# A change to a kernel

A Trainium2 kernel in raw Bass. Each change is traced through the code before it is run; then its result is given, and at the end why.

## The inputs

From the reference program:

~~~python
kernel_name = 'mk_xattn_ffn_d1_seqx_r4_8e1ab7'
~~~

The reference program's inputs, by name, type and shape:

~~~text
x: float32 [64, 256, 256]
ctx_1024: float32 [64, 120, 256]
L0_xattn_Wq: float32 [256, 256]
L0_xattn_bq: float32 [256]
L0_xattn_Wk: float32 [256, 256]
L0_xattn_bk: float32 [256]
L0_xattn_Wv: float32 [256, 256]
L0_xattn_bv: float32 [256]
L0_xattn_ln_gamma: float32 [256]
L0_xattn_ln_beta: float32 [256]
L0_ffn_gate_w: float32 [16, 256]
L0_ffn_expert_w: float32 [16, 256, 256]
L0_ffn_expert_b: float32 [16, 256]
~~~

## The kernel

This version passes the check below. Parts that the changes do not touch are left out, as marked.

~~~python
from contextlib import ExitStack
import concourse.bass as bass
from concourse import mybir
F32 = mybir.dt.float32
F32R = mybir.dt.float32r
BF16 = mybir.dt.bfloat16
I32 = mybir.dt.int32
U32 = mybir.dt.uint32
ALU = mybir.AluOpType
ACT = mybir.ActivationFunctionType
AX_X = mybir.AxisListType.X
P = 128
NB, S, D = 64, 256, 256
SC = 120
NH = 16
E = 16
NT = S // P
KC = D // P
TOK = NB * S
SCALE = (D // NH) ** -0.5
EPS = 1e-5
W0_COL, W1_COL, S_COL, ID_COL, POS_COL, RANK_COL, E0_COL, E1_COL = range(D, D + 8)
ROW = D + 8
FULL = D + ROW
BINS = E // 2
REGION = TOK + P
MIDDLES = BINS * REGION
TILES = TOK // P + BINS
SPARE = (BINS + 1) * REGION
ROWS = SPARE + BINS * P
# ... lines 31 to 36 stand in the diff
FILL = TILES // FILLS
WHOLE_PAIRS = TOK // P // 2
TRIPS = (WHOLE_PAIRS + BINS) // PAIRS
MIXED = PAIRS - BINS
WARM_START, WARM_ATTEND, WARM_H2, WARM_GATE, WARM_TABLE, WARM_LOADS, WARM_BOUNDARY, WARM_ROWS = 12, 7, 4, 6, 17, 18, 36, 4
# ... lines 42 to 78 left out
def pair_number(k, i, j):
    return i * PAIRS + (k * TRIPS * PAIRS + j)
def mixed_pair(i, j):
    return isinstance(i, int) and i == TRIPS - 1 and MIXED <= j < PAIRS
def rows_loaded(k, i, j):
    n = j % PAIRS
    each_pass = 32 * TRIPS - 16 * (n >= MIXED)
    return i * 32 + (32 * (j // PAIRS) + 32 - 16 * mixed_pair(i, j) + k * each_pass - 16 * (k + 1) * (n == 0))
def put_count(k, i, j):
    n = j % PAIRS
    each_pass = 32 * TRIPS - 16 * (n >= MIXED - 1)
    return i * 32 + (32 * (j // PAIRS) + k * each_pass)
def first_trip(i):
    return isinstance(i, int) and i == 0
def table_reader(nc, eng, table, column, max_val):
    regs = [eng.alloc_register(f"column{column}_{n}") for n in range(V)]
    def read(k, i):
        count = min(P - i * V, V) if isinstance(i, int) else V
        row = column * 2 + k
        eng.load(regs[0:count], table[row:row + 1, bass.ds(i * V, count)])
        return [nc.snap(r, min_val=0, max_val=max_val[k]) for r in regs[0:count]]
# ... lines 100 to 106 stand in the diff
            return ctx.enter_context(nc.sbuf_tensor(name, shape, dt))
        def ps(name, shape, dt=F32):
            return ctx.enter_context(nc.psum_tensor(name, shape, dt))
        def sem(name):
            return ctx.enter_context(nc.semaphore(name))
        ident = sb("ident", [P, P])
# ... lines 113 to 115 left out
        before = sb("before", [P, P], BF16)
        not_before = sb("not_before", [P, P], BF16)
        head_mask = sb("head_mask", [P, KC, P])
# ... lines 119 to 125 stand in the diff
        eps = sb("eps", [P, 1])
        wq = sb("wq", [P, KC, D])
        wg = sb("wg", [P, KC, E])
# ... lines 129 to 141 left out
        pad_facts = sb("pad_facts", [P, 2, E, ROW - D])
        y = sb("y", [P, V, D])
# ... lines 144 to 151 left out
        q_t = sb("q_t", [P, KC, NT, P])
# ... lines 153 to 155 left out
        rows = sb("rows", [P, 4, NT, ROW])
# ... lines 157 to 171 left out
        cnt_i = sb("cnt_i", [P, 2, E], I32)
        cnt_f = sb("cnt_f", [P, 2, E])
        tiles_i = sb("tiles_i", [P, 2, E], I32)
# ... lines 175 to 181 stand in the diff
        reached = sb("reached", [P, 2, E])
# ... lines 183 to 199 stand in the diff
        slab_sum = row_flat[:, 4 * D:8 * D].rearrange("p (m j) -> p m j", m=ROW_CHUNKS)
        we_minus = row_flat[:, 8 * D:8 * D + KC * GROUP * D].rearrange("p (c n) -> p c n", c=KC)
        put_at = sb("put_at", [P, V], I32)
        row_head = sb("row_head", [P, RB, 2, KC, P], F32R)
# ... lines 204 to 209 stand in the diff
        ps_mg = ps("ps_mg", [P, 512])
        ps_att = ps("ps_att", [P, NT, D])
        ps_h2t = ps("ps_h2t", [P, KC, NT, P])
        ps_rank = ps("ps_rank", [P, 512])
        ktv = ps_mg[:, 0:D]
        logits = ps_mg[:, D:D + NT * E].rearrange("p (t e) -> p t e", e=E)
        rank = ps_rank[:, 0:NT * 2 * E].rearrange("p (t c e) -> p t c e", t=NT, e=E)
        ps_rt = [ps_ht, ps_h2t] + [b[:].rearrange("p (t c n) -> p t c n", t=2, c=KC) for b in (ps_mg, ps_rank)]
        ps_y = [ps_att] + [b[:].rearrange("p (t d) -> p t d", t=2) for b in (ps_q[1], ps_kv, ps_q[0])]
        YB = len(ps_y)
# ... lines 220 to 246 left out
        s_init = sem("dram_fill_written")
        s_prefill = sem("second_bins_filled")
# ... lines 249 to 291 left out
        s_pick = sem("rank_picked")
        s_pos = sem("positions_ready")
        s_end = sem("rank_ends_ready")
# ... lines 295 to 300 stand in the diff
        s_prt0 = sem("first_row_tile_transposed")
        s_rhead0 = sem("first_row_tile_head_ready")
        s_rt0 = sem("first_row_tile_copied")
        s_py0 = sem("first_tile_multiplied")
        s_y0 = sem("first_tile_result_ready")
        s_loc0 = sem("first_second_position_step")
        s_sum0 = sem("first_tile_rows_summed")
        s_mixed = sem("mixed_tiles_found")
        s_weights = sem("mixed_weights_ready")
        s_mixed_loc = sem("mixed_second_position_step")
# ... lines 311 to 316 left out
        s_loc = sem("second_position_step")
        s_part = [sem(f"partial_sums_loaded{n}") for n in range(SPLIT_PAIRS)]
        s_sum2 = sem("pair_rows_summed")
        s_put = [sem(f"pair_rows_put{n}") for n in range(PAIRS)]
# ... lines 321 to 325 left out
        def piece(n):
            return slice(n * E * D // WE_PIECES, (n + 1) * E * D // WE_PIECES)
        def expert(e):
            return slice(e * D, (e + 1) * D)
        def group(g):
            return slice(g * GROUP * D, (g + 1) * GROUP * D)
        block = ctx.enter_context(nc.Block())
        @block.sync
        def _(sp):
            def load(b):
                n = b.buf(4)
                if b.c >= 4:
                    sp.wait_ge(s_xb, (b - 4).times(1, 1))
                    sp.wait_ge(s_h, (b - 4).times(1, 1))
                    sp.wait_ge(s_crest, (b - 4).times(1, 1))
                sp.dma_start(x_sb[:, n], batch_of(x_v, b)).then_inc(s_x[n], 16)
                sp.dma_start(c_sb[:, n], batch_of(ctx_t, b)).then_inc(s_c[n], 16)
            load(Batch(0))
            wkv_of = wkv_t.rearrange("(c p) n -> p c n", p=P)
            for c in range(KC):
                sp.dma_start(wkv[:, c, :], wkv_of[:, c, :]).then_inc(s_wkv[c], 16)
            sp.dma_start(wq[:], wq_t.rearrange("(c p) n -> p c n", p=P)).then_inc(s_wq, 16)
            load(Batch(1))
            sp.dma_start(bq_sb[:], bq).then_inc(s_wq, 16)
            sp.dma_start(kv_bias[:], bkv.partition_broadcast(SC)).then_inc(s_bkv, 16)
            sp.dma_start(beta_sb[:], beta.partition_broadcast(P)).then_inc(s_beta, 16)
            sp.dma_start(gamma_sb[:], gamma.partition_broadcast(P)).then_inc(s_gamma, 16)
            sp.dma_start(wg[:], gate_t.rearrange("(c p) n -> p c n", p=P)).then_inc(s_wg, 16)
            sp.dma_start(be_in[:], be.rearrange("(p n) -> p n", p=P)).then_inc(s_be_in, 16)
            load(Batch(2))
            load(Batch(3))
            sp.dma_start(slab_sum.rearrange("p m j -> p (m j)"), we_slabs[0]).then_inc(s_slab0, 16)
            def prepare_experts(step):
                if step == SUM_STEP + 1:
                    sp.wait_ge(s_less, 2)
                    sp.dma_start(be_dram.rearrange("(p m) -> p m", p=P), be_less[:, 1]).then_inc(s_ebd, 16)
                for n in pieces(step - 4, 1):
                    sp.dma_start(we[:, :, piece(n)],
                                 we_t.rearrange("(c p) n -> p c n", p=P)[:, :, piece(n)]
                                 ).then_inc(s_we[n // (WE_PIECES // 2)], 16)
                if step in (LEAD - 4, LEAD - 3):
                    q = step - (LEAD - 4)
                    spare = bins[0][SPARE + 4 * q * P:SPARE + 4 * (q + 1) * P, :].rearrange("(j p) d -> p j d", p=P)
                    sp.dma_start(spare[:, :, 0:D], zeros[:, 0:D].unsqueeze(1).to_broadcast([P, 4, D])
                                 ).then_inc(s_init, 16)
# ... lines 371 to 380 stand in the diff
                rows1 = bins[1][n * FILL * P:(n + 1) * FILL * P, :].rearrange("(n p) d -> p n d", p=P)
                sp.dma_start(rows1[:, :, 0:2 * D], zeros[:].unsqueeze(1).to_broadcast([P, FILL, 2 * D])
                             ).then_inc(s_prefill, 16)
                sp.dma_start(rows1[:, :, 2 * D:FULL], facts_of_all[:, j * FILL:(j + 1) * FILL, :]
                             ).then_inc(s_prefill, 16)
            def step(s):
                nxt = s + 4
                if nxt.exists():
                    load(nxt)
                if s.c < LEAD:
                    prepare_experts(s.c)
                if LEAD <= s.c < LEAD + FILLS:
                    fill_second(s.c - LEAD)
            dense_steps(step, 0, NB)
            for n in range(4):
                sp.wait_ge(s_row[n], 32 * (NB // 4))
            sp.wait_ge(s_init, 2 * 16 * 3)
            sp.wait_ge(s_table, 1)
            first_rows = table_reader(nc, sp, table, 0, [ROWS - P, DUMP - P])
            mixed_regs = [sp.alloc_register(f"mixed_{n}") for n in range(BINS)]
            def mixed_rows(k):
                sp.wait_ge(s_mixed, 1)
                sp.load(mixed_regs, mixed_at[0:1, k, :])
                return [nc.snap(r, min_val=0, max_val=(ROWS - P, DUMP - P)[k]) for r in mixed_regs]
# ... lines 405 to 409 left out
            def load_first(k, i):
                firsts = rows_of(k, i)
                for j in range(PAIRS):
                    if not first_trip(i):
                        sp.wait_ge(s_put[j], put_count(k, i, j))
                    for t in range(1 if mixed_pair(i, j) else 2):
                        sp.dma_start(row_in[:, 2 * j + t, D:FULL], bins[k][bass.ds(firsts[2 * j + t], P), :]
                                     ).then_inc(s_in0 if first_trip(i) and j + t == 0 else s_in[j], 16)
            def load_second(k, i):
                firsts = rows_of(k, i)
                def load_part(j, low, high, landed):
                    for t in range(2 * j, 2 * j + (1 if mixed_pair(i, j) else 2)):
                        first = first_trip(i) and t == 0 and landed is s_in[0]
                        sp.dma_start(row_in[:, t, low:high], bins[k][bass.ds(firsts[t], P), low:high]
                                     ).then_inc(s_in0 if first else landed, 16)
                if first_trip(i):
                    for j in range(PAIRS):
                        sp.wait_ge(s_put[j], put_count(1, 0, j))
                    load_part(0, D, FULL, s_in[0])
                    for j in range(1, SPLIT_PAIRS):
                        load_part(j, D, FULL, s_in[j])
                        load_part(j - 1, 0, D, s_part[j - 1])
                    load_part(SPLIT_PAIRS - 1, 0, D, s_part[SPLIT_PAIRS - 1])
                    for j in range(SPLIT_PAIRS, PAIRS):
                        load_part(j, 0, FULL, s_in[j])
                else:
                    for j in range(PAIRS):
                        sp.wait_ge(s_sum2, pair_number(k, i, j) - PAIRS + 1)
                        load_part(j, 0, FULL, s_in[j])
            expert_bodies(sp, load_first, 0, peel_first=1, peel_last=1)
            expert_bodies(sp, load_second, 1, peel_first=1, peel_last=1)
            for j in range(PAIRS):
                sp.wait_ge(s_put[j], put_count(2, 0, j))
        @block.gpsimd
        def _(pool):
            steps = [0]
            def done(ins):
                steps[0] += 1
                ins.then_inc(s_step, 1)
                pool.wait_ge(s_step, steps[0])
            done(pool.memset(ident[:], 0.0))
            pool.affine_select(out=ident[:], in_=ident[:], compare_op=ALU.not_equal, fill=1.0, base=0,
                               pattern=[[-1, P]], channel_multiplier=1).then_inc(s_ident, 1)
# ... lines 453 to 455 left out
            done(pool.affine_select(out=before[:], in_=ones_bf[:], compare_op=ALU.is_gt, fill=0.0, base=0,
                                    pattern=[[1, P]], channel_multiplier=-1))
            done(pool.affine_select(out=not_before[:], in_=ones_bf[:], compare_op=ALU.is_ge, fill=0.0, base=0,
                                    pattern=[[-1, P]], channel_multiplier=1))
            def context_rest(b):
# ... lines 461 to 463 left out
                pool.tensor_tensor(c_rest[:, b.buf(2)], c_sb[:, b.buf(4)],
                                   c_head[:, b.buf(2)].bitcast(F32),
                                   ALU.subtract).then_inc(s_crest, 1)
# ... lines 467 to 470 left out
            done(pool.affine_select(out=mask, in_=mask, compare_op=ALU.is_ge, fill=0.0, base=0,
                                    pattern=[[0, KC], [-G, P // G], [0, G]], channel_multiplier=1))
            pool.affine_select(out=mask, in_=mask, compare_op=ALU.is_ge, fill=0.0, base=G - 1,
# ... lines 474 to 481 stand in the diff
            base = bin_base[:].rearrange("p t c (r o) -> p t c r o", o=2)
            for t in range(NT):
                done(pool.iota(base[:, t, 0, :, 0], [[-REGION, BINS]], base=1 - REGION, channel_multiplier=0,
                               allow_small_or_imprecise_dtypes=True))
# ... lines 486 to 496 stand in the diff
            done(pool.memset(rows[:, :, :, D:ROW], 0.0))
            ids = rows[:].bitcast(I32)[:, :, :, ID_COL]
            pool.iota(ids, [[S, 4], [1, NT]], base=0, channel_multiplier=NT).then_inc(s_const, 1)
            pool.wait_ge(s_beta, 16)
            def make_pads():
                pool.wait_ge(s_const, 1)
                done(pool.memset(zeros[:], 0.0))
                done(pool.memset(pad_facts[:], 0.0))
                done(pool.memset(pad_facts[:, :, :, E1_COL - D], -1.0))
                number = pad_facts[:].bitcast(I32)
                done(pool.iota(number[:, :, :, RANK_COL - D], [[E * P, 2], [P, E]], base=DUMP, channel_multiplier=1))
                pool.iota(number[:, :, :, ID_COL - D], [[E * P, 2], [P, E]], base=PAD_ID,
                          channel_multiplier=1).then_inc(s_const, 1)
            def add_slab(n):
                if n == 1:
                    pool.wait_ge(s_slab0, 16)
                else:
                    pool.wait_ge(s_slab, 16 * (n - 1))
                pool.dma_start(slab_sum.rearrange("p m j -> p (m j)"), we_slabs[n], accum_op=ALU.add
                               ).then_inc(s_slab, 16)
            def add_bias(g):
# ... lines 518 to 522 left out
                pool.dma_start(we[:, :, group(g)],
                               be_dram[group(g)].partition_broadcast(P).unsqueeze(1).to_broadcast([P, KC, GROUP * D]),
# ... lines 525 to 528 left out
            def step(s):
# ... lines 530 to 534 left out
                if s.exists():
                    n = s.buf(2)
                    pool.wait_ge(s_x[s.buf(4)], s.uses(4, 16))
                    pool.tensor_tensor(x_beta[:, n], x_sb[:, s.buf(4)],
                                       beta_sb[:].unsqueeze(1).to_broadcast([P, NT, D]),
# ... lines 540 to 543 left out
                if f.exists():
                    r = rows[:, f.buf(4)]
                    if f.c >= 4:
                        pool.wait_ge(s_row[f.buf(4)], (f - 4).uses(4, 32))
                        ids = r[:, :, ID_COL].bitcast(I32)
# ... lines 549 to 551 left out
                    if f.c < NB - 1:
                        pool.wait_ge(s_w0, f.times(1, 1))
                        pool.tensor_tensor(r[:, :, W1_COL], r[:, :, W0_COL], exps[:, :, E + 1], ALU.mult).then_inc(s_w1, 1)
# ... lines 555 to 559 left out
                    if f.c == 0:
                        pool.wait_ge(s_init, 32)
                    for t in range(NT):
                        pool.indirect_dma_start(
                            out=bins[0], in_=r[:, t, :],
                            out_offset=bass.IndirectOffsetOnAxis(
                                ap=r[:, t, POS_COL:POS_COL + 1].bitcast(I32), axis=0),
# ... lines 567 to 576 left out
            pool.wait_ge(s_prefill, 2 * 16 * FILLS)
            def put(k, i):
                for j in range(PAIRS):
                    first = first_trip(i) and j == 0
                    if not first:
                        pool.wait_ge(s_sum2, pair_number(k, i, j) + 1)
                        settle(pool, s_passed)
                    last = isinstance(i, int) and i == TRIPS - 1
                    for t in range(2 * j, 2 * j + (1 if last and j >= MIXED - 1 else 2)):
                        if first:
                            pool.wait_ge(s_sum2 if t else s_sum0, pair_number(k, i, j) + 1 if t else k + 1)
                            settle(pool, s_passed)
                        pool.indirect_dma_start(
                            out=bins[1] if k == 0 else out, in_=row_in[:, t, :] if k == 0 else y[:, t, :],
                            out_offset=bass.IndirectOffsetOnAxis(ap=put_at[:, t:t + 1], axis=0),
# ... lines 592 to 595 left out
        def _(pe):
# ... lines 597 to 599 left out
            def start_ranks():
                pe.wait_ge(s_const, 1)
                pe.matmul(ps_rank[:, 0:NT * 2 * E], ones_row[:], bin_base[0:1].rearrange("o t c e -> o (t c e)"),
# ... lines 603 to 619 left out
            def attend(b):
# ... lines 621 to 624 left out
                for t in range(NT):
                    for c in range(KC):
                        mm = pe.matmul(ps_att[:, t, c * P:(c + 1) * P], q_t[:, c, t, :], kvm[:, c, :],
                                       start=True, stop=True)
                mm.then_inc(s_patt, 1)
            def transpose_h(b):
# ... lines 631 to 635 left out
                for c in range(KC):
                    for t in range(NT):
                        mm = pe.transpose(ps_ht[:, c, t, :], h[:, b.buf(4), t, c * P:(c + 1) * P], ident[:])
# ... lines 639 to 658 left out
            def transpose_h2(b):
# ... lines 660 to 662 left out
                for c in range(KC):
                    for t in range(NT):
                        mm = pe.transpose(ps_h2t[:, c, t, :], rows[:, b.buf(4), t, c * P:(c + 1) * P], ident[:])
# ... lines 666 to 722 left out
                    gate(s - 2)
            dense_steps(step, 0, NB + 3)
            close_ranks(Batch(NB - 1)).then_inc(s_end, 1)
# ... lines 726 to 731 stand in the diff
                    at = D + c * P
                    mm = pe.transpose(bank[:, t, c, :],
                                      row_in[:, 2 * (j % PAIRS) + t, at:at + P], ident[:])
                return mm
            def transpose_rows(k, i, j):
                pe.wait_ge(s_in[j % PAIRS], rows_loaded(k, i, j))
# ... lines 738 to 744 left out
            def offsets(k, i):
                at = places(k, i)
                if isinstance(i, int) and i == TRIPS - 1:
                    pe.load(expert_regs, expert_at[:])
                    at = at + [nc.snap(r, min_val=0, max_val=(E - 1) * D) for r in expert_regs]
                return at
# ... lines 751 to 758 left out
            def products_tile(j, t, at, bank):
                return products_with(j, t, bass.ds(at[2 * j + t], D), bank[:, t, :])
            def products(k, i, j, at):
                pe.wait_ge(s_rt, pair_number(k, i, j) + 1)
                bank = ps_y[j % YB]
                if mixed_pair(i, j):
                    for o in range(2):
                        mm = products_with(j, 0, bass.ds(at[2 * j + o], D), bank[:, o, :])
                else:
                    products_tile(j, 0, at, bank)
                    mm = products_tile(j, 1, at, bank)
                mm.then_inc(s_py, 1)
            def first_pair(k, at, bank):
# ... lines 772 to 777 left out
                products_tile(0, 0, at, first_y[0]).then_inc(s_py0, 1)
                transpose_rows(k, 0, 1)
                pe.wait_ge(s_rt, pair_number(k, 0, 0) + 1)
                products_tile(0, 1, at, first_y[1]).then_inc(s_py, 1)
            def multiply(k, i):
                at = first_at if first_trip(i) else offsets(k, i)
                for j in range(PAIRS):
                    starting = first_trip(i) and j < 2
                    ending = isinstance(i, int) and i == TRIPS - 1 and j >= PAIRS - 2
                    if not starting and not ending:
                        transpose_rows(k, i, j + 2)
# ... lines 789 to 794 stand in the diff
                if k == 1:
                    keep_warm(ps_rank, WARM_BOUNDARY)
                first_at = offsets(k, 0)
                first_pair(k, first_at, (ps_q[0], ps_rank)[k])
                expert_bodies(pe, multiply, k, peel_first=1, peel_last=1)
        @block.scalar
        def _(act):
# ... lines 802 to 818 left out
            def copy_q(b, dc):
# ... lines 820 to 824 left out
                act.activation(q_t[:, dc, :, :].rearrange("p t n -> p (t n)"), ps_q[dc][:, 0:S], ACT.Identity,
# ... lines 826 to 903 left out
            def head_rows(k, i, j):
                number = pair_number(k, i, j)
                act.wait_ge(s_prt, number + 1)
                if not (isinstance(number, int) and number < RB):
                    act.wait_ge(s_py, number + 1 - RB)
                tiles = slice(0, 1 if mixed_pair(i, j) else 2)
                act.activation(row_head[:, j % RB, tiles], ps_rt[j % RB][:, tiles], ACT.Copy).then_inc(s_rhead, 1)
# ... lines 911 to 913 left out
            def weigh(k, i, j):
                act.wait_ge(s_py, pair_number(k, i, j) + 1)
                bank = ps_y[j % YB]
                if mixed_pair(i, j):
                    act.wait_ge(s_weights, k * BINS // 2 + (j - MIXED) // 2 + 1)
# ... lines 919 to 925 left out
            def first_pairs(k):
                number = pair_number(k, 0, 0)
                act.wait_ge(s_prt0, k + 1)
                if k == 1:
                    act.wait_ge(s_py, number + 1 - RB)
                act.activation(row_head[:, 0, 0], first_rt[0][:, 0], ACT.Copy).then_inc(s_rhead0, 1)
                act.wait_ge(s_prt, number + 1)
# ... lines 933 to 936 left out
                act.wait_ge(s_py, number + 1)
# ... lines 938 to 952 left out
        def _(dve):
# ... lines 954 to 958 left out
            def mean_shift(n, b):
                dve.wait_ge(s_rstd[n], b.times(1, 1))
                dve.scalar_tensor_tensor(out=nmr[:], in0=st[:, n, b.buf(2), :, 1], scalar=-1.0,
                                         in1=rstd[:, n, b.buf(2), :], op0=ALU.mult, op1=ALU.mult).then_inc(s_nmr[n], 1)
            def copy_scores(b):
# ... lines 964 to 966 left out
                dve.tensor_tensor(scores, logits, rstd[:, 2, b.buf(2), :].unsqueeze(2).to_broadcast([P, NT, E]),
                                  ALU.mult).then_inc(s_sc, 1)
# ... lines 969 to 972 left out
            def score_gaps(b):
                dve.wait_ge(s_top, b.times(1, 1))
                dve.tensor_tensor(gaps[:], scores_top[:, :, 0:E + 2], top[:, :, 0:1].to_broadcast([P, NT, E + 2]),
                                  ALU.subtract).then_inc(s_gap, 1)
# ... lines 977 to 987 left out
            def sum_exps(b):
                dve.wait_ge(s_exp, b.times(1, 1))
                dve.tensor_reduce(sums[:], exps[:, :, 0:E], AX_X, ALU.add).then_inc(s_sums, 1)
# ... lines 991 to 993 left out
            def first_weights(b):
                dve.wait_ge(s_inv, b.times(1, 1))
                dve.tensor_tensor(rows[:, b.buf(4), :, W0_COL], inverse[:], rstd[:, 2, b.buf(2), :],
                                  ALU.mult).then_inc(s_w0, 1)
            def second_weights(b):
                dve.wait_ge(s_w0, b.times(1, 1))
                r = rows[:, b.buf(4)]
                dve.tensor_tensor(r[:, :, W1_COL], r[:, :, W0_COL], exps[:, :, E + 1], ALU.mult).then_inc(s_w1, 1)
            def pick_ranks(b):
                dve.wait_ge(s_prk, b.times(1, 1))
                dve.tensor_tensor(picked[:], rank.rearrange("p t c e -> p (t c) e"),
                                  onehot[:, b.buf(2)].rearrange("p t c e -> p (t c) e"),
                                  ALU.mult).then_inc(s_pick, 1)
# ... lines 1007 to 1024 left out
            def mask_ktv(b):
# ... lines 1026 to 1028 left out
                dve.tensor_tensor(kvm[:].rearrange("p c n -> p (c n)"), ktv,
                                  head_mask[:].rearrange("p c n -> p (c n)"), ALU.mult).then_inc(s_m, 1)
# ... lines 1031 to 1037 left out
            def finish_x1(b):
# ... lines 1039 to 1043 left out
                for t in range(NT):
                    dve.scalar_tensor_tensor(out=x1[:, b.buf(2), t, :], in0=scaled[:, t, :],
                                             scalar=rstd[:, 1, b.buf(2), t:t + 1],
                                             in1=x_beta[:, b.buf(2), t, :], op0=ALU.mult,
                                             op1=ALU.add).then_inc(s_x1, 1)
            def centre_gate():
                dve.wait_ge(s_gsum, 1)
                dve.scalar_tensor_tensor(out=wg_centred[:], in0=ps_fold[:, 0:E].unsqueeze(1).to_broadcast([P, KC, E]),
                                         scalar=1.0 / D, in1=wg[:], op0=ALU.mult, op1=ALU.add).then_inc(s_gfold, 1)
            def bias_less_sums():
                dve.wait_ge(s_slab, 16 * (SLABS - 1))
                dve.wait_ge(s_be_in, 16)
                dve.tensor_reduce(w_sums[:], slab_sum, AX_X, ALU.add).then_inc(s_wsum, 1)
                dve.wait_ge(s_wsum, 1)
                dve.tensor_tensor(be_less[:, 0], be_in[:], w_sums[:], ALU.subtract).then_inc(s_less, 1)
                dve.wait_ge(s_less, 1)
                dve.tensor_scalar(be_less[:, 1], be_less[:, 0], 1.0 / D, None, ALU.mult).then_inc(s_less, 1)
            def step(s):
                p, b, f, nxt = s - 1, s - 2, s - 3, s + 1
                if s.c == 0:
                    for c in range(KC):
# ... lines 1065 to 1067 left out
                        dve.tensor_tensor(wkv_rest[:, c, :], wkv[:, c, :], wkv_head[:, c, :].bitcast(F32),
                                          ALU.subtract).then_inc(s_wkvr, 1)
# ... lines 1070 to 1125 left out
            def done(*ins):
                steps[0] += 1
                ins[-1].then_inc(s_tab, 1)
                dve.wait_ge(s_tab, steps[0])
# ... lines 1130 to 1132 left out
            sh = shift[:, 0, 0:E].rearrange("p (r o) -> p r o", o=2)
            ends = totals[:, 0].rearrange("p (r o) -> p r o", o=2)
            many, tp, first_runs, upto_pairs = [b.rearrange("p c (r o) -> p c r o", o=2)
# ... lines 1136 to 1138 left out
            done(dve.tensor_tensor(cnt_f[:], totals, base_less[:], ALU.subtract),
                 dve.tensor_tensor(cnt_i[:], totals, base_less[:], ALU.subtract))
            done(dve.tensor_scalar(tiles_i[:], cnt_i[:], bits, None, ALU.logical_shift_right))
            dve.tensor_scalar(first_runs[:, :, :, 0], ceilings[:, :, :, 0], -1.0, 0.0, ALU.add, ALU.max)
# ... lines 1143 to 1150 stand in the diff
            dve.tensor_scalar(first_runs[:, :, :, 1], left_i[:], -1.0, 0.0, ALU.add, ALU.max)
            done(dve.tensor_scalar(tp[:, :, :, 1], left_i[:], -1.0, 0.0, ALU.add, ALU.max))
            dve.tensor_scalar(sh[:, :, 0], ends[:, :, 0], -1.0, 1.0, ALU.mult, ALU.add)
            dve.scalar_tensor_tensor(out=sh[:, :, 1], in0=tp[:, 0, :, 1], scalar=-float(P), in1=ends[:, :, 1],
                                     op0=ALU.mult, op1=ALU.add)
# ... lines 1156 to 1160 left out
            done(dve.tensor_scalar(shift[:, 0, E:E + 1], upto[:, 0, E - 1:E], -float(P), float(SPARE), ALU.mult, ALU.add),
                 dve.tensor_tensor(before_e, upto, tiles_f[:], ALU.subtract))
            done(dve.scalar_tensor_tensor(out=shift[:, 0, 0:E], in0=before_e[:, 0], scalar=-float(P),
                                          in1=shift[:, 0, 0:E], op0=ALU.mult, op1=ALU.add),
# ... lines 1165 to 1210 stand in the diff
                dve.tensor_tensor(here, iota_e[:].unsqueeze(1).to_broadcast([P, many, E]),
                                  facts[:, :, E1_COL:E1_COL + 1].to_broadcast([P, many, E]), ALU.is_equal).then_inc(done, 1)
                dve.wait_ge(done, at + 1)
                dve.tensor_tensor(worth, here, base1[:].unsqueeze(1).to_broadcast([P, many, E]),
                                  ALU.mult).then_inc(done, 1)
# ... lines 1216 to 1233 stand in the diff
                w = D + (W0_COL, W1_COL)[k]
                dve.tensor_tensor(mixed_weights[:, :, bins],
# ... lines 1236 to 1242 stand in the diff
                                                scalar=row_in[:, slot, D + S_COL:D + S_COL + 1],
                                                in1=bank[:, t, :], op0=ALU.subtract, op1=ALU.add)
            def place_pair(j):
                pair = slice(2 * j, 2 * j + 2)
                dve.tensor_copy(put_at[:, pair], row_in[:, pair, D + ID_COL].bitcast(I32))
            def sum_rows(k, i, j):
                number = pair_number(k, i, j)
                dve.wait_ge(s_y, number + 1)
                if mixed_pair(i, j):
# ... lines 1252 to 1255 left out
                    else:
                        dve.wait_ge(s_put[j], put_count(k, i, j))
                        dve.tensor_copy(put_at[:, slot:slot + 1], row_in[:, slot, D + ID_COL:D + ID_COL + 1].bitcast(I32))
# ... lines 1259 to 1261 left out
                    dve.wait_ge(s_half, k * BINS + j - MIXED + 1)
                    at = dve.tensor_tensor(total, bank[:, 1, :], total, ALU.add)
                elif k == 0:
                    sum_tile(j, 0, ps_y[j % YB])
                    at = sum_tile(j, 1, ps_y[j % YB])
                else:
                    if isinstance(number, int) and number < TRIPS * PAIRS + SPLIT_PAIRS:
                        dve.wait_ge(s_part[j], 32)
                    if not (isinstance(number, int) and number < (TRIPS + 1) * PAIRS):
                        dve.wait_ge(s_put[j % PAIRS], put_count(k, i, j))
                    out_of = ps_y[j % YB]
                    j = j % PAIRS
                    pair = slice(2 * j, 2 * j + 2)
                    place_pair(j)
                    at = dve.tensor_tensor(y[:, pair], out_of[:], row_in[:, pair, 0:D], ALU.add)
                at.then_inc(s_sum2, 1)
            def first_pairs(k):
                number = pair_number(k, 0, 0)
# ... lines 1280 to 1282 left out
                    return dve.tensor_tensor(y[:, t], first_y[t][:, t, :], row_in[:, t, 0:D], ALU.add)
                for t, (headed, rested, count) in enumerate(((s_rhead0, s_rt0, k + 1), (s_rhead, s_rt, number + 1))):
                    dve.wait_ge(headed, count)
# ... lines 1286 to 1292 stand in the diff
                dve.wait_ge(s_y0, k + 1)
                sum_one(0).then_inc(s_sum0, 1)
                rest_rows(k, 0, 1)
# ... lines 1296 to 1307 stand in the diff
                for j in range(4 if first_trip(i) else 0, PAIRS):
                    rest_rows(k, i, j)
# ... lines 1310 to 1316 stand in the diff
                for j in range(PAIRS - 2, PAIRS):
                    sum_rows(k, TRIPS - 1, j)
def kernel(**inputs):
# ... lines 1320 to 1324 left out
    arrays = {
        "x": c(g["x"].reshape(TOK, D)),
# ... lines 1327 to 1340 left out
    args = [nc.dram_tensor(f"in_{n}", a.shape, mybir.dt.from_np(a.dtype), kind="ExternalInput").ap()
            for n, a in arrays.items()]
    out = nc.dram_tensor("out_rows", (OUT_ROWS, D), F32, kind="ExternalOutput").ap()
    build(nc, *args, out)
    r = run_bass_kernel_spmd(nc, [{f"in_{n}": a for n, a in arrays.items()}], core_ids=[0])
    return r.results[0]["out_rows"][0:TOK].reshape(NB, S, D)
~~~

## The check

Each version is built for the chip and then run in the instruction-level simulator with its race detector on. The run must end, and the outputs must be finite and agree with the reference within bounds. A version can fail by a data race, a semaphore race, a deadlock, NaN or inf, wrong values, a read of memory that it has not written, or a refusal by the build. The simulator fills memory that was never written with NaN and refuses most reads of bytes that still belong to an earlier tile. The race detector takes semaphore waits and drains, with what follows from them, as order. Queue order serves between TensorE's matmuls and transposes, except in the row-tile case below; on another engine it does not order a compute instruction's write after an earlier compute instruction's read, whatever the distance. It also counts as data races, when nothing orders them, two engines on one PSUM bank and 32-partition quadrant, reads included; two matmuls from different row tiles of one tiling mode into one bank and quadrant; and two Pool instructions in which different Q7 cores both read or both write the same 16 partitions, the cores being counted from each operand's start partition. A wait on an engine's compute instruction covers its earlier compute instructions. Most reads of SBUF or PSUM bytes last written under another tensor's name are refused, padding included.

## Change 1, to the kernel above

~~~diff
--- before.py
+++ after.py
@@ -31,6 +31,7 @@
 PAD_ID = TOK
 OUT_ROWS = TOK + 2 * E * P
 DUMP = TILES * P
+BUMP = DUMP + 2 * E * P
 LEAD, FILLS, FACTS = 12, 34, 8
 V = 24
 PAIRS = V // 2
@@ -100,7 +101,7 @@
     return read
 def build(nc, x, ctx_t, wkv_t, wq_t, gate_t, we_t, we_slabs, bkv, be, bq, gamma, beta, out):
     bins = [nc.dram_tensor("bins0", [ROWS, ROW], F32, kind="Internal").ap(),
-            nc.dram_tensor("bins1", [DUMP + 2 * E * P, FULL], F32, kind="Internal").ap()]
+            nc.dram_tensor("bins1", [BUMP + TILES * P, FULL], F32, kind="Internal").ap()]
     be_dram = nc.dram_tensor("be_dram", [E * D], F32, kind="Internal").ap()
     with ExitStack() as ctx:
         def sb(name, shape, dt=F32):
@@ -119,7 +120,6 @@
         iota_e = sb("iota_e", [P, E])
         id_step = sb("id_step", [P, NT], I32)
         tile_no = sb("tile_no", [P, 1])
-        dump_of = sb("dump_of", [P, BINS])
         bin_base = sb("bin_base", [P, NT, 2, E])
         base_less = sb("base_less", [P, 2, E])
         expert_at = sb("expert_at", [1, E], I32)
@@ -175,7 +175,6 @@
         tiles_f = sb("tiles_f", [P, 2, E])
         over = sb("over", [P, 2, BINS])
         left_i = sb("left_i", [P, 2, BINS], I32)
-        left_f = sb("left_f", [P, 2, BINS])
         scan = sb("scan", [P, 2, 2, E // 2 + E])
         shift = sb("shift", [P, 2, E + 1])
         delta = sb("delta", [P, 2, E])
@@ -183,17 +182,21 @@
         reached_d = sb("reached_d", [P, 2, E])
         found = sb("found", [P, 2, 2])
         table = sb("table", [4, P], I32)
-        early = sb("early", [P, BINS])
-        edges = sb("edges", [P, 2, 3, BINS])
-        behind = sb("behind", [P, 2, 3, BINS])
+        floor_step = sb("floor_step", [P, E])
+        reached_f = sb("reached_f", [P, E])
+        floor = sb("floor", [P, 1])
+        cut = sb("cut", [P, 2, BINS])
         masks = sb("masks", [P, 2, 2, BINS])
-        valid = sb("valid", [P, BINS])
         mixed_at = sb("mixed_at", [P, 2, BINS], I32)
         mixed_weights = sb("mixed_weights", [P, 2, BINS])
-        place_of = sb("place_of", [P, 2, 2])
         base1 = sb("base1", [P, E])
         marks = sb("marks", [P, 2, 4, E])
         base_of = sb("base_of", [P, 4])
+        there = sb("there", [P, 4])
+        own_bump = sb("own_bump", [P, TILES])
+        bump = sb("bump", [P, TILES])
+        slack = sb("slack", [P, 1])
+        last = sb("last", [P, BINS])
         row_in = sb("row_in", [P, V, FULL])
         row_flat = row_in[:].rearrange("p v r -> p (v r)")
         wkv = row_flat[:, 0:4 * D].rearrange("p (c n) -> p c n", c=KC)
@@ -204,6 +207,7 @@
         row_rest = sb("row_rest", [P, RB, 2, KC, P], F32R)
         wkv_head, wkv_rest = [b[:].rearrange("p b t c n -> p (b t c n)")[:, 0:KC * 2 * D]
                               .rearrange("p (c n) -> p c n", c=KC) for b in (row_head, row_rest)]
+        new_rows = q_t[:, 0, 0, :]
         ps_ht = ps("ps_ht", [P, KC, NT, P])
         ps_kv = ps("ps_kv", [P, 2 * D])
         ps_q = [ps(f"ps_q{n}", [P, 512]) for n in range(KC)]
@@ -295,6 +299,9 @@
         s_tab = sem("table_step")
         s_found = sem("table_columns_ready")
         s_tt = sem("table_transposed")
+        s_new = sem("new_rows_of_tiles_ready")
+        s_spread = sem("new_rows_spread")
+        s_bump = sem("repeated_rows_marked")
         s_table = sem("table_placed")
         s_in = [sem(f"row_pair_loaded{n}") for n in range(PAIRS)]
         s_in0 = sem("first_row_tile_loaded")
@@ -371,10 +378,10 @@
                     sp.dma_start(spare[:, :, D:ROW], pad_facts[:, 1, 4 * q:4 * q + 4, :]).then_inc(s_init, 16)
                 if step == 0:
                     sp.wait_ge(s_const, 2)
-                    ends = bins[0][0:MIDDLES, :].rearrange("(r n) d -> n r d", n=REGION)[REGION - P:REGION]
+                    ends = bins[0][REGION:REGION + MIDDLES, :].rearrange("(r n) d -> n r d", n=REGION)[0:P]
                     sp.dma_start(ends[:, :, 0:D], zeros[:, 0:D].unsqueeze(1).to_broadcast([P, BINS, D])
                                  ).then_inc(s_init, 16)
-                    sp.dma_start(ends[:, :, D:ROW], pad_facts[:, 0, 0:BINS, :]).then_inc(s_init, 16)
+                    sp.dma_start(ends[:, :, D:ROW], pad_facts[:, 0, BINS:2 * BINS, :]).then_inc(s_init, 16)
             facts_of_all = pad_facts[:].rearrange("p a e d -> p (a e) d")
             def fill_second(n):
                 j = n % FACTS
@@ -474,8 +481,6 @@
                                pattern=[[0, KC], [G, P // G], [0, G]], channel_multiplier=-1).then_inc(s_mask, 1)
             done(pool.iota(iota_e[:], [[1, E]], base=0, channel_multiplier=0,
                            allow_small_or_imprecise_dtypes=True))
-            done(pool.iota(dump_of[:], [[P, BINS]], base=DUMP + BINS * P, channel_multiplier=1,
-                           allow_small_or_imprecise_dtypes=True))
             done(pool.iota(tile_no[:], [[P, 1]], base=0, channel_multiplier=1,
                            allow_small_or_imprecise_dtypes=True))
             done(pool.memset(bin_base[:], 0.0))
@@ -486,11 +491,15 @@
                 done(pool.iota(base[:, t, 0, :, 1], [[REGION, BINS]], base=REGION, channel_multiplier=0,
                                allow_small_or_imprecise_dtypes=True))
             done(pool.memset(shift[:, 1, 0:1], 0.0))
+            done(pool.iota(own_bump[:], [[P, TILES]], base=BUMP, channel_multiplier=1,
+                           allow_small_or_imprecise_dtypes=True))
             done(pool.iota(expert_at[:], [[D, E]], base=0, channel_multiplier=0))
             done(pool.iota(shift[:, 1, 1:E + 1].rearrange("p (q o) -> p q o", o=2), [[P, BINS], [0, 2]], base=P,
                            channel_multiplier=0, allow_small_or_imprecise_dtypes=True))
-            done(pool.memset(edges[:, 1, 0, :], 0.0))
-            done(pool.memset(edges[:, 1, 2, :], float(P)))
+            steps_of = floor_step[:].rearrange("p (r o) -> p r o", o=2)
+            for o, sign in enumerate((1, -1)):
+                done(pool.iota(steps_of[:, :, o], [[sign * REGION, BINS]], base=sign * REGION, channel_multiplier=0,
+                               allow_small_or_imprecise_dtypes=True))
             done(pool.tensor_scalar(base_less[:], bin_base[:, 0], float(1 - P), None, ALU.add))
             done(pool.memset(scan[:, :, :, 0:E // 2], 0.0))
             done(pool.iota(id_step[:], [[0, NT]], base=4 * S, channel_multiplier=0))
@@ -726,6 +735,8 @@
             keep_warm(ps_q[0], WARM_TABLE)
             pe.wait_ge(s_found, 1)
             pe.transpose(ps_kv[0:4, 0:P], found[:].rearrange("p q c -> p (q c)"), ident[:]).then_inc(s_tt, 1)
+            pe.wait_ge(s_new, 1)
+            pe.matmul(ps_rank[:, 0:P], new_rows, ident[:], start=True, stop=True).then_inc(s_spread, 1)
             keep_warm(ps_q[0], WARM_LOADS)
             def transpose_tile(j, t, bank):
                 for c in range(KC):
@@ -789,6 +800,8 @@
                     if not (first_trip(i) and j == 0):
                         products(k, i, j, at)
                     if starting:
+                        if k == 0 and j + 2 == 3:
+                            pe.wait_ge(s_bump, 2)
                         transpose_rows(k, i, j + 2)
             pe.wait_ge(s_wrest, 16 * GROUPS)
             for k in range(2):
@@ -1143,8 +1156,6 @@
             done(dve.tensor_scalar(tp[:, :, :, 0], ceilings[:, :, :, 0], -1.0, 0.0, ALU.add, ALU.max))
             done(dve.scalar_tensor_tensor(out=over[:], in0=tp[:, :, :, 0], scalar=-float(P), in1=many[:, :, :, 0],
                                           op0=ALU.mult, op1=ALU.add))
-            dve.scalar_tensor_tensor(out=left_f[:], in0=over[:], scalar=float(1 - P), in1=many[:, :, :, 1],
-                                     op0=ALU.add, op1=ALU.add)
             done(dve.scalar_tensor_tensor(out=left_i[:], in0=over[:], scalar=float(1 - P), in1=many[:, :, :, 1],
                                           op0=ALU.add, op1=ALU.add))
             done(dve.tensor_scalar(left_i[:], left_i[:], bits, None, ALU.logical_shift_right))
@@ -1165,46 +1176,52 @@
                  dve.tensor_tensor(reached[:], tile_no[:].unsqueeze(2).to_broadcast([P, 2, E]), upto, ALU.is_ge))
             done(dve.tensor_tensor(delta[:], shift[:, :, 1:E + 1], shift[:, :, 0:E], ALU.subtract),
                  dve.tensor_reduce(found[:, 1], reached[:], AX_X, ALU.add))
-            done(dve.tensor_tensor(reached_d[:], reached[:], delta[:], ALU.mult))
-            done(dve.tensor_reduce(found[:, 0], reached_d[:], AX_X, ALU.add))
-            done(dve.tensor_tensor(found[:, 0], found[:, 0], shift[:, :, 0], ALU.add))
-            dve.scalar_tensor_tensor(out=found[:, 0], in0=tile_no[:].to_broadcast([P, 2]),
-                                     scalar=float(P), in1=found[:, 0], op0=ALU.mult, op1=ALU.add)
+            done(dve.tensor_tensor(reached_f[:], reached[:, 0], floor_step[:], ALU.mult),
+                 dve.tensor_tensor(reached_d[:], reached[:], delta[:], ALU.mult))
+            done(dve.tensor_reduce(floor[:], reached_f[:], AX_X, ALU.add),
+                 dve.tensor_reduce(found[:, 0], reached_d[:], AX_X, ALU.add))
+            done(dve.scalar_tensor_tensor(out=found[:, 0], in0=tile_no[:].to_broadcast([P, 2]),
+                                          scalar=float(P), in1=found[:, 0], op0=ALU.mult, op1=ALU.add))
+            dve.scalar_tensor_tensor(out=slack[:], in0=found[:, 0, 0:1], scalar=shift[:, 0, 0:1], in1=floor[:],
+                                     op0=ALU.add, op1=ALU.subtract)
+            dve.scalar_tensor_tensor(out=found[:, 0, 0:1], in0=found[:, 0, 0:1], scalar=shift[:, 0, 0:1], in1=floor[:],
+                                     op0=ALU.add, op1=ALU.max)
             dve.tensor_scalar(found[:, 1], found[:, 1], float(E - 1), float(D), ALU.min,
                               ALU.mult).then_inc(s_found, 1)
             bases = base1[:].rearrange("p (r o) -> p r o", o=2)
             before_pairs, upto_pairs = [b.rearrange("p c (r o) -> p c r o", o=2) for b in (before_e, upto)]
             gone = shift[:, 1, 0:E].rearrange("p (r o) -> p r o", o=2)[:, :, 0]
             middles = bin_base[:, 0, 0].rearrange("p (r o) -> p r o", o=2)[:, :, 1]
+            dve.tensor_scalar(new_rows, slack[:].to_broadcast([P, P]), float(P), float(P), ALU.add,
+                              ALU.min).then_inc(s_new, 1)
             done(dve.scalar_tensor_tensor(out=bases[:, :, 0], in0=before_pairs[:, 1, :, 0], scalar=float(P), in1=gone,
                                           op0=ALU.mult, op1=ALU.add))
             done(dve.scalar_tensor_tensor(out=bases[:, :, 1], in0=many[:, 1, :, 0], scalar=float(1 - P),
                                           in1=bases[:, :, 0], op0=ALU.add, op1=ALU.add))
             dve.wait_ge(s_tt, 1)
             dve.tensor_copy(table[:], ps_kv[0:4, 0:P]).then_inc(s_table, 1)
-            done(dve.tensor_scalar(early[:], left_f[:, 0], float(1 - 2 * P), 0.0, ALU.add, ALU.min),
-                 dve.tensor_scalar(edges[:, 1, 1], over[:, 1], float(1 - P), None, ALU.add))
-            dve.tensor_scalar(edges[:, 0, 0], early[:], -1.0, None, ALU.mult)
-            done(dve.scalar_tensor_tensor(out=edges[:, 0, 1], in0=over[:, 0], scalar=float(1 - P), in1=early[:],
-                                          op0=ALU.add, op1=ALU.subtract),
-                 dve.scalar_tensor_tensor(out=valid[:], in0=tp[:, 0, :, 1], scalar=-float(P), in1=many[:, 0, :, 1],
+            done(dve.tensor_scalar(cut[:], over[:], float(1 - P), None, ALU.add),
+                 dve.scalar_tensor_tensor(out=last[:], in0=tp[:, 0, :, 1], scalar=-float(P), in1=many[:, 0, :, 1],
                                           op0=ALU.mult, op1=ALU.add))
+            done(dve.tensor_scalar(last[:], last[:], float(1 - P), 0.0, ALU.add, ALU.max))
+            done(dve.tensor_tensor(last[:], last[:], cut[:, 0], ALU.add))
             dve.scalar_tensor_tensor(out=mixed_at[:, 1], in0=upto_pairs[:, 1, :, 0], scalar=float(P), in1=gone,
                                      op0=ALU.mult, op1=ALU.add)
-            dve.tensor_tensor(mixed_at[:, 0], middles, edges[:, 0, 1], ALU.subtract).then_inc(s_mixed, 1)
-            done(dve.scalar_tensor_tensor(out=edges[:, 0, 2], in0=valid[:], scalar=float(1 - P), in1=edges[:, 0, 1],
-                                          op0=ALU.add, op1=ALU.add))
-            done(dve.tensor_tensor(behind[:].rearrange("p c n q -> p (c n q)"),
-                                   tile_no[:].to_broadcast([P, 2 * 3 * BINS]),
-                                   edges[:].rearrange("p c n q -> p (c n q)"), ALU.is_ge))
-            done(dve.tensor_tensor(masks[:], behind[:, :, 0:2], behind[:, :, 1:3], ALU.subtract),
-                 dve.tensor_tensor(valid[:], behind[:, 0, 0], behind[:, 0, 2], ALU.subtract))
+            dve.tensor_tensor(mixed_at[:, 0], middles, cut[:, 0], ALU.subtract).then_inc(s_mixed, 1)
+            for o, side in enumerate((ALU.is_lt, ALU.is_ge)):
+                i = dve.tensor_tensor(masks[:, :, o], tile_no[:].unsqueeze(2).to_broadcast([P, 2, BINS]), cut[:], side)
+            done(i)
+            dve.wait_ge(s_spread, 1)
+            for these, limit in ((slice(0, P), ps_rank[:, 0:P]), (slice(P, TILES), last[:])):
+                dve.scalar_tensor_tensor(out=bump[:, these], in0=limit, scalar=tile_no[:, 0:1], in1=own_bump[:, these],
+                                         op0=ALU.is_le, op1=ALU.mult).then_inc(s_bump, 1)
+            dve.wait_ge(s_bump, 2)
             def rest_rows(k, i, j):
                 dve.wait_ge(s_rhead, pair_number(k, i, j) + 1)
                 tiles = slice(0, 1 if mixed_pair(i, j) else 2)
                 dve.tensor_tensor(row_rest[:, j % RB, tiles], ps_rt[j % RB][:, tiles],
                                   row_head[:, j % RB, tiles].bitcast(F32), ALU.subtract).then_inc(s_rt, 1)
-            def locate(tiles, done, at, bins=None):
+            def locate(tiles, first, done, at):
                 many = len(range(tiles.start, tiles.stop, tiles.step or 1))
                 facts = row_in[:, tiles, D:FULL]
                 here, worth = marks[:, 0, 0:many], marks[:, 1, 0:many]
@@ -1216,18 +1233,10 @@
                 dve.wait_ge(done, at + 2)
                 dve.tensor_reduce(base_of[:, 0:many], worth, AX_X, ALU.add).then_inc(done, 1)
                 dve.wait_ge(done, at + 3)
-                ranks = facts[:, :, RANK_COL].bitcast(I32)
-                if bins is None:
-                    dve.tensor_tensor(put_at[:, tiles], base_of[:, 0:many], ranks, ALU.add)
-                else:
-                    there, kept = place_of[:, 0, 0:many], place_of[:, 1, 0:many]
-                    dve.tensor_tensor(there, base_of[:, 0:many], ranks, ALU.add).then_inc(done, 1)
-                    dve.wait_ge(done, at + 4)
-                    dve.tensor_tensor(kept, there, dump_of[:, bins], ALU.subtract).then_inc(done, 1)
-                    dve.wait_ge(done, at + 5)
-                    dve.tensor_tensor(there, kept, valid[:, bins], ALU.mult).then_inc(done, 1)
-                    dve.wait_ge(done, at + 6)
-                    dve.tensor_tensor(put_at[:, tiles], there, dump_of[:, bins], ALU.add)
+                dve.tensor_tensor(there[:, 0:many], base_of[:, 0:many], facts[:, :, RANK_COL].bitcast(I32),
+                                  ALU.add).then_inc(done, 1)
+                dve.wait_ge(done, at + 4)
+                dve.tensor_tensor(put_at[:, tiles], there[:, 0:many], bump[:, bass.ds(first, many)], ALU.max)
             def mixed_pairs(k, j):
                 bins = slice(j - 1 - MIXED, j + 1 - MIXED)
                 tiles = slice(2 * j - 2, 2 * j + 1, 2)
@@ -1236,7 +1245,7 @@
                                   row_in[:, tiles, w].unsqueeze(1).to_broadcast([P, 2, 2]),
                                   masks[:, k, :, bins], ALU.mult).then_inc(s_weights, 1)
                 if k == 0:
-                    locate(tiles, s_mixed_loc, 3 * (j - 1 - MIXED), bins)
+                    locate(tiles, P + j - 1 - MIXED, s_mixed_loc, 4 * (j - 1 - MIXED) // 2)
             def sum_tile(j, t, bank):
                 slot = 2 * (j % PAIRS) + t
                 return dve.scalar_tensor_tensor(out=row_in[:, slot, 0:D], in0=row_in[:, slot, D:2 * D],
@@ -1286,7 +1295,7 @@
                     dve.tensor_tensor(row_rest[:, 0, t], first_rt[t][:, t], row_head[:, 0, t].bitcast(F32),
                                       ALU.subtract).then_inc(rested, 1)
                 if k == 0:
-                    locate(slice(0, 2), s_loc0, 0)
+                    locate(slice(0, 2), 0, s_loc0, 0)
                 else:
                     dve.wait_ge(s_part[0], 32)
                     place_pair(0)
@@ -1296,12 +1305,12 @@
                 dve.wait_ge(s_y, number + 1)
                 sum_one(1).then_inc(s_sum2, 1)
                 if k == 0:
-                    locate(slice(2, 4), s_loc0, 3)
+                    locate(slice(2, 4), 2, s_loc0, 4)
                 rest_rows(k, 0, 2)
                 sum_rows(k, 0, 1)
                 rest_rows(k, 0, 3)
                 if k == 0:
-                    locate(slice(4, 8), s_loc, 0)
+                    locate(slice(4, 8), 4, s_loc, 0)
             def choice(k, i):
                 if first_trip(i):
                     first_pairs(k)
@@ -1310,7 +1319,8 @@
                     if j % 2 == 1 and mixed_pair(i, j):
                         mixed_pairs(k, j)
                     elif k == 0 and j % 2 == 1:
-                        locate(slice(2 * j - 2, 2 * j + 2), s_loc, i * (3 * PAIRS // 2) + 3 * (j // 2) - 3)
+                        locate(slice(2 * j - 2, 2 * j + 2), i * V + (2 * j - 2), s_loc,
+                               i * (4 * PAIRS // 2) + (4 * (j // 2) - 4))
                     sum_rows(k, i, j - 2)
             for k in range(2):
                 expert_bodies(dve, choice, k, peel_first=1, peel_last=1)
~~~

### Trace

1. Hunks in order.
- `BUMP` is added. `bins1` grows to `BUMP + TILES * P` rows.
- SBUF: `dump_of`, `left_f`, `early`, `edges`, `behind`, `valid` and `place_of` go. `floor_step`, `reached_f`, `floor`, `cut`, `there`, `own_bump`, `bump`, `slack` and `last` come. `new_rows` is a view of `q_t[:, 0, 0, :]`.
- Semaphores `s_new`, `s_spread` and `s_bump` are added.
- The bin 0 padding region moves from region ends to the starts of regions 1 to 8, and its facts come from `pad_facts[:, 0, BINS:2 * BINS]`.
- Pool: iotas for `own_bump` and `floor_step`; the ones for `dump_of` and `edges` go.
- PE: a matmul into `ps_rank[:, 0:P]` after `s_new`, and a wait on `s_bump` before pair 3 is transposed in pass 0.
- DVE: table building is rewritten around `floor`, `slack`, `cut`, `last`, `masks` and `bump`.
- `locate` takes `first` and makes four increments; its callers' bases change.

2. Sizes and indices. TILES = 128 + 8 = 136, so DUMP = 17408, BUMP = 17408 + 4096 = 21504, and `bins1` has 21504 + 17408 = 38912 rows. `own_bump[p, t]` is BUMP + 128t + p, at most 38911. That is in bounds and exact in fp32. The largest `bump` slice in the mixed part starts at P + j - 1 - MIXED. PAIRS is 12 and BINS 8, so MIXED is 4; j = 5, 7, 9, 11 give 128, 130, 132, 134, ending at 136. The last ordinary slice on trip 5 is 120 + 4 to 128. These close.

3. Do the `locate` counts agree? It now increments for `here`, `worth`, the reduce and `there`: four. `s_loc0` is used at 0 and 4. For `s_mixed_loc`, `4 * (j - 1 - MIXED) // 2` gives 0, 4, 8, 12. For `s_loc`, the first trip calls j = 3 (base 0), 5, 7, 9, 11, ending at 20. Trip 1 with j = 1 uses 24 + 0 - 4 = 20. Trip 2 with j = 1 uses 44, after 20 + 24. Closed.

4. The PE matmul. `new_rows` is stationary, [128, 128], and `ident` is moving, so output[m, n] = `new_rows[n, m]`, the slack of tile n on every partition. The output is 128 fp32 columns in one bank. The operands are fp32 in SBUF, which is legal. DVE reads the result after `dve.wait_ge(s_spread, 1)`. `bump` then gets 128 columns from PSUM plus 8 from `last`, each a single PSUM tensor input.

5. Is `ps_rank` overwritten while DVE reads it? `ps_rt[3]` is `ps_rank`, and pair 3 is the first pair that `ps_rt` maps there in pass 0. At j = 1 `starting` holds and j + 2 == 3, so `pe.wait_ge(s_bump, 2)` stands before `transpose_rows(k, i, j + 2)`. Both `bump` instructions increment `s_bump`, and the first is the reader of PSUM. `first_rt` and `first_y` are defined in lines left out, so their banks are not judged. The warm-up matmuls printed after the new one target `ps_q[0]`.

6. Deadlock around `s_bump`? Its increments need `s_spread`, which needs `s_new`, which precedes DVE's wait on `s_tt`. PE does the `found` transpose on `s_found`, then waits on `s_new`; DVE reaches both increments without needing either. DVE's wait on `s_bump` stands before any `rest_rows`, while PE needs `s_bump` only at pair 3. No cycle appears.

7. Is `q_t` free when `new_rows` is written? It is written by ACT's `copy_q` and read by PE in `attend`. The table stage on DVE follows its last dense step, which depends on attention through `s_patt`; the exact closing waits are left out. It keeps the tensor name `q_t`, so there is no foreign-name read.

8. The DVE table steps, line by line. `done` increments `s_tab` on the last of its instructions and waits, which covers the earlier ones. `reached_f` and `reached_d` are followed by a wait; `floor` and `found[:, 0]` are followed by a wait; the in-place multiply by P of `found[:, 0]` is wrapped in `done`. Next come two bare instructions:
`dve.scalar_tensor_tensor(out=slack[:], in0=found[:, 0, 0:1], ...)`
`dve.scalar_tensor_tensor(out=found[:, 0, 0:1], in0=found[:, 0, 0:1], ...)`
The first reads `found[:, 0, 0:1]` and the second writes those same four bytes per partition. Is there a wait between? The first has no `then_inc`, and no `wait_ge` stands between them. Both are printed in full in one hunk, so nothing hidden separates them. The check states that queue order on an engine other than TensorE does not order a write after an earlier read, whatever the distance. This is an unordered write-after-read on VectorE.

9. Next, `slack` itself. It is written by the first bare instruction and read by `dve.tensor_scalar(new_rows, slack[:].to_broadcast([P, P]), ...)`. Between them stand the `found[:, 0, 0:1]` write, the `found[:, 1]` instruction carrying `.then_inc(s_found, 1)`, and four Python view definitions that issue nothing. DVE never waits on `s_found`. So this read-after-write has no semaphore either. The Trainium skill's VectorE page says the pipeline DRAIN does not make a same-engine read-after-write safe, and that a semaphore or one intervening DVE op removed the stale reads it measured. Two ops intervene here, so stale data is doubtful on silicon, but the detector counts semaphore waits and drains, and there is neither. Step 8 does not depend on this.

10. Does some wait order the pair of step 8 indirectly? The first wait after it on DVE is in `done(... bases[:, :, 0] ...)`, behind both instructions. The last wait before it is the one after the multiply by P, ahead of both. Neither separates them. The removed block had `done(dve.tensor_tensor(found[:, 0], found[:, 0], shift[:, :, 0], ALU.add))` before a single final in-place write, with no second reader of `found[:, 0]` in that stretch.

11. Remaining places. `masks` is two bare instructions followed by `done(i)`, on disjoint halves, after `cut` was waited for. `last` is finished under `done` before `bump` reads it. `there` is written after three waits on `done` in each `locate`, which cover the preceding call's read of it. `floor_step` and `own_bump` are filled on Pool under `done` during setup. Bin 0 padding reads `pad_facts[:, 0, 8:16]`, inside E = 16, and covers rows up to 8 * REGION + P, below SPARE = 9 * REGION. These close.

12. Weighing. The access pair of step 8 is in straight-line code and happens once on every schedule, with nothing ordering it. The unfenced read of `slack` in step 9 is second. Values, counts, bounds and banks trace clean where printed. The forecast is a data race on `found[:, 0, 0:1]`, between the read that forms `slack` and the in-place write behind it.

Verdict before the run: it fails with a data race (chance of passing: 7 in 100).

### Result

The version failed with a data race.

~~~text
RaceCondition: Single-core race (core 0)
READ(slack) without proper synchronization with prior op WRITE(slack) which is DVE instruction #1511, but this READ is only synchronized with DVE instructions through #1510.
Prior Instruction I-17636 : DVE TensorScalarPtr wait:S[table_step]>=17 out=[dt.float32@slack_set:[[1, 128], [1, 1]]] in=[dt.float32@found_set:[[4, 128], [1, 1]], dt.float32@shift_set:[[34, 128], [1, 1]], dt.float32@floor_set:[[1, 128], [1, 1]]] op0=AluOpType.add reverse0=False op1=AluOpType.subtract reverse1=False apply_transpose=False is_tensor_scalar_addr=False is_scalar_tensor_tensor=True is_tensor_tensor_scan=False negate_second_output=False 
Current Instruction I-17639 : DVE TensorScalarPtr out=[dt.float32@q_t_set:[[512, 128], [1, 128]]] in=[dt.float32@slack_set:[[1, 128], [0, 128]], 128, 128] op0=AluOpType.add reverse0=False op1=AluOpType.min reverse1=False apply_transpose=False is_tensor_scalar_addr=False is_scalar_tensor_tensor=False is_tensor_tensor_scan=False negate_second_output=False  update:S[new_rows_of_tiles_ready]++1
~~~

## Trying a fix

Step 9 found this: I-17636 (DVE #1511) writes `slack`, and I-17639 forms `new_rows` from it while synchronized only through #1510. The repair must put a DVE wait or an explicit drain between them. Placed directly behind the `slack` write, it also separates step 8's pair.

~~~diff
--- before.py
+++ after.py
@@ -1183,6 +1183,6 @@
             done(dve.scalar_tensor_tensor(out=found[:, 0], in0=tile_no[:].to_broadcast([P, 2]),
                                           scalar=float(P), in1=found[:, 0], op0=ALU.mult, op1=ALU.add))
-            dve.scalar_tensor_tensor(out=slack[:], in0=found[:, 0, 0:1], scalar=shift[:, 0, 0:1], in1=floor[:],
-                                     op0=ALU.add, op1=ALU.subtract)
+            done(dve.scalar_tensor_tensor(out=slack[:], in0=found[:, 0, 0:1], scalar=shift[:, 0, 0:1], in1=floor[:],
+                                          op0=ALU.add, op1=ALU.subtract))
             dve.scalar_tensor_tensor(out=found[:, 0, 0:1], in0=found[:, 0, 0:1], scalar=shift[:, 0, 0:1], in1=floor[:],
                                      op0=ALU.add, op1=ALU.max)
~~~

`done` increments `s_tab` on the `slack` write and makes DVE wait for it, so both the in-place write of `found[:, 0, 0:1]` and the read for `new_rows` follow it in order. Later `done` targets come from `steps[0]` and shift together. DVE waits only on its own completed instruction, so no cycle appears. The remaining risk is a hidden fault in the overlapped tiles, the `q_t` reuse or a PSUM bank in left-out lines; the printed counts close. Chance of passing: 80 in 100.

The patched version passed the check.

The run confirms that a wait behind the `slack` write clears the reported race and that the check finds no other fault; the patched version was not run on a chip. The patch cures the fault for the check and keeps the whole change. Because it also orders step 8's pair, the run does not show whether that pair needed a wait. By the check's rule, a DVE wait on the `slack` write or on a later DVE compute instruction would also clear the reported race if it stood anywhere before the read for `new_rows`.

## Why change 1 failed

The deciding rule comes from the check: semaphore waits and drains count as order, and queue order on VectorE does not. Before the change there was no `slack`, and the `done` on the addition of `shift[:, :, 0]` stood ahead of the last in-place write of `found[:, 0]`.

For a chip, the Trainium skill says the VectorE DRAIN does not make a same-engine read-after-write safe, yet that one intervening DVE op removed the stale reads it measured. Two ops intervene here.

On a chip. Only the checker objects to this; by the code and the pages no harm to the result on a chip follows (not run).

The trace in hindsight. Step 9 decided it. The trace ranked it second, so its leading cause was not the one reported.

Step 12 is false in its forecast of "a data race on `found[:, 0, 0:1]`"; the message names `slack`. Step 8 quotes its lines rightly and they have no wait between them, but its pair was not reported, although its write stands ahead of I-17639. The patched version orders that pair too, so the runs neither bear it out as a fault for this checker nor show why it was not reported.

The counts of steps 2, 3 and 11 recompute. Steps 5 and 7 leaned on left-out lines. Some slips of the trace do not bear on the fault: step 1 counts the removed `edges` fills as iotas, where the diff shows `pool.memset`; step 4 calls the matmul's output the slack, where `new_rows` holds the smaller of slack + P and P, and gives each `bump` instruction a PSUM input, where the second reads `last[:]` in SBUF; step 5 says that the warm-up matmuls printed after the new one target `ps_q[0]`, where the printed `keep_warm(ps_rank, WARM_BOUNDARY)` does not, though it runs only for `k == 1`; and steps 8 and 10 speak of a multiply by P of `found[:, 0]`, where the code adds `tile_no` times P to it.

To carry over. When a DVE table sequence gains a new intermediate, find the semaphore wait or drain that orders each read of it after its write; a `then_inc` that only another engine waits on gives DVE no order, unless DVE then waits on something that follows from that wait.
